# A change to a kernel

A Trainium2 kernel in Tile for eight cores. Each change is traced through the code before it is run; then its result is given, and at the end why.

## The inputs

From the reference program:

~~~python
kernel_name = 'mk_sandwich_d1_jaxref_r4_0ccf14'
_drawn_inputs = setup_float32
def setup_float32(seed: int=0):
    np.random.seed(seed)
    _w = jnp.asarray
    def _L0_attn_setup():
        import jax, jax.numpy as jnp
        import numpy as np
        HIDDEN = 256
        NUM_HEAD = 16
        HEAD_DIM = HIDDEN // NUM_HEAD
        B, S = (2, 512)
        key = jax.random.key(0)
        ks = jax.random.split(key, 9)
        std = 1.0 / np.sqrt(HIDDEN)
        x = jax.random.normal(ks[0], (B, S, HIDDEN), dtype=jnp.float32)
        Wq = jax.random.normal(ks[1], (HIDDEN, HIDDEN), dtype=jnp.float32) * std
        Wk = jax.random.normal(ks[2], (HIDDEN, HIDDEN), dtype=jnp.float32) * std
        Wv = jax.random.normal(ks[3], (HIDDEN, HIDDEN), dtype=jnp.float32) * std
        Wo = jax.random.normal(ks[4], (HIDDEN, HIDDEN), dtype=jnp.float32) * std
        bq = jax.random.normal(ks[5], (HIDDEN,), dtype=jnp.float32) * std
        bk = jax.random.normal(ks[6], (HIDDEN,), dtype=jnp.float32) * std
        bv = jax.random.normal(ks[7], (HIDDEN,), dtype=jnp.float32) * std
        bo = jax.random.normal(ks[8], (HIDDEN,), dtype=jnp.float32) * std
        return {'x': x, 'Wq': Wq, 'bq': bq, 'Wk': Wk, 'bk': bk, 'Wv': Wv, 'bv': bv, 'Wo': Wo, 'bo': bo}
    _L0_attn_in = _L0_attn_setup()
    def _L0_ffn_setup():
        import jax, jax.numpy as jnp
        import numpy as np
        HIDDEN = 256
        INTER = 1024
        key = jax.random.key(0)
        k1, k2, k3, k4, k5 = jax.random.split(key, 5)
        hidden_states = jax.random.normal(k1, (4, 512, HIDDEN), dtype=jnp.float32)
        W1 = jax.random.normal(k2, (HIDDEN, INTER), dtype=jnp.float32) * (1.0 / np.sqrt(HIDDEN))
        b1 = jax.random.normal(k3, (INTER,), dtype=jnp.float32) * 0.02
        W2 = jax.random.normal(k4, (INTER, HIDDEN), dtype=jnp.float32) * (1.0 / np.sqrt(INTER))
        b2 = jax.random.normal(k5, (HIDDEN,), dtype=jnp.float32) * 0.02
        return {'hidden_states': hidden_states, 'W1': W1, 'b1': b1, 'W2': W2, 'b2': b2}
    _L0_ffn_in = _L0_ffn_setup()
    _d = {'L0_attn_x': _L0_attn_in['x'], 'L0_attn_Wq': _L0_attn_in['Wq'], 'L0_attn_bq': _L0_attn_in['bq'], 'L0_attn_Wk': _L0_attn_in['Wk'], 'L0_attn_bk': _L0_attn_in['bk'], 'L0_attn_Wv': _L0_attn_in['Wv'], 'L0_attn_bv': _L0_attn_in['bv'], 'L0_attn_Wo': _L0_attn_in['Wo'], 'L0_attn_bo': _L0_attn_in['bo'], 'L0_ffn_W1': _L0_ffn_in['W1'], 'L0_ffn_b1': _L0_ffn_in['b1'], 'L0_ffn_W2': _L0_ffn_in['W2'], 'L0_ffn_b2': _L0_ffn_in['b2']}
    _x0 = _d['L0_attn_x']
    _d['L0_attn_x'] = jax.random.normal(jax.random.fold_in(jax.random.key(0), 1), (1, 4096, 256), dtype=_x0.dtype)
    del _x0
    return _d
def setup_float32(seed=0):
    import zlib
    import numpy as np
    out = dict(_drawn_inputs(seed))
    spreads = {}
    factors = {'L0_attn_bk': 8.0, 'L0_ffn_b1': 4.787, 'L0_ffn_b2': 3.454}
    for name, (base, spread) in spreads.items():
        noise = np.random.default_rng([zlib.crc32(name.encode()), seed]).standard_normal(out[name].shape)
        drawn = base * np.exp(spread * noise) if base else spread * noise
        out[name] = jnp.asarray(drawn.astype(out[name].dtype))
    for name, factor in factors.items():
        out[name] = (out[name] * factor).astype(out[name].dtype)
    return out
def setup_inputs():
    return {k: jnp.asarray(v).astype(jnp.bfloat16) for k, v in setup_float32(0).items()}
~~~

## The kernel

This version passes the check below.

~~~python
import numpy as np
import concourse.bass as bass
import concourse.tile as tile
from concourse import mybir
BF = mybir.dt.bfloat16
F32 = mybir.dt.float32
ALU = mybir.AluOpType
ACTF = mybir.ActivationFunctionType
NCH = 4
ORDER = [3, 0, 1, 2]
EPS = 1e-5
GROUPS = [list(range(8))]
def input_shard_spec():
    return {}
def _consts():
    import ml_dtypes
    ident = np.eye(128, dtype=np.float32).astype(ml_dtypes.bfloat16)
    p = np.arange(128)
    par = np.stack([(p // 16) % 2 == 0, (p // 16) % 2 == 1], 1).astype(np.float32).astype(ml_dtypes.bfloat16)
    di = np.arange(16)
    mask = np.stack([(8 * di[None, :] + r >= p[:, None]) for r in range(8)], 0)
    mask = mask.transpose(1, 0, 2).astype(np.float32).astype(ml_dtypes.bfloat16)
    return ident, par, mask
DIAG = [
    [(0, 0), (1, 0)],
    [(0, 1), (1, 1), (0, 6)],
    [(0, 2), (1, 2), (0, 4)],
    [(0, 3), (1, 3), (0, 5), (1, 5)],
]
DIAG_HALF = [(1, 4), (1, 6), (0, 7), (1, 7)]
def make_sets(c):
    banks = []
    full = [[(0, t, 0, 128), (1, t, 0, 128)] for t in range(8 * c)]
    diag = [[(b, 8 * c + e, 16 * e, 128 - 16 * e) for b, e in row] for row in [DIAG_HALF] + DIAG]
    for us in (full + diag[1:] + diag[:1] if c == ORDER[0] else diag + full):
        for j in range(4):
            banks.append((j, us, sum(2 * u[3] for u in us)))
    sets, cur = [], []
    for bk_ in banks:
        if len(cur) == 3 or (cur and cur[0][2] != bk_[2]):
            sets.append(cur)
            cur = []
        cur.append(bk_)
    sets.append(cur)
    return sets
def kernel(tc, ins, outs):
    nc = tc.nc
    x = ins["L0_attn_x"]
    out = outs[0]
    ident_np, par_np, mask_np = _consts()
    ident_d = nc.inline_tensor(ident_np, name="c_ident")
    par_d = nc.inline_tensor(par_np, name="c_par")
    mask_d = nc.inline_tensor(mask_np, name="c_mask")
    from contextlib import ExitStack
    with ExitStack() as st:
        cp = st.enter_context(tc.sbuf_pool(name="cp", bufs=1))
        wp = st.enter_context(tc.sbuf_pool(name="wp", bufs=2))
        pp = st.enter_context(tc.sbuf_pool(name="pp", bufs=10))
        ps = st.enter_context(tc.psum_pool(name="ps", bufs=1))
        st.enter_context(tc.manual_schedule())
        xf = x[0]
        xk_v = xf.rearrange("(g i p) d -> g p i d", i=4, p=128)
        xo_v = xf.rearrange("(g r p) d -> g p r d", r=8, p=128)
        xq_v = xf.rearrange("(c p r) d -> c p r d", p=128, r=8)
        xk = [cp.tile([128, 4, 256], BF, name=f"xk{g}") for g in range(2)]
        xo = cp.tile([128, 3, 256], BF, name="xo")
        xq = cp.tile([128, NCH, 256], BF, name="xq")
        ident = cp.tile([128, 128], BF, name="ident")
        wk = cp.tile([128, 2, 256], BF, name="wk")
        wq = cp.tile([128, 2, 256], BF, name="wq")
        wv = cp.tile([128, 2, 256], BF, name="wv")
        bk = cp.tile([128, 2], BF, name="bk")
        par = cp.tile([128, 2], BF, name="par")
        brow = cp.tile([128, 512], BF, name="brow")
        ones0 = cp.tile([128, 512], BF, name="ones0")
        bvB = cp.tile([128, 256], BF, name="bvB")
        mask = cp.tile([128, 16], BF, name="mask")
        epsT = cp.tile([128, 1], F32, name="epsT")
        neghalf = cp.tile([128, 8], F32, name="neghalf")
        scr = cp.tile([128, 2], F32, name="scr")
        c0 = ORDER[0]
        pidA = nc.scalar.partition_id()
        nc.sync.dma_start(out=xk[0][:, 0:1, :], in_=xk_v[0, :, 0:1, :])
        nc.sync.dma_start(out=xk[0][:, 1:4, :], in_=xk_v[0, :, 1:4, :])
        nc.scalar.dma_start(out=xq[:, c0, :].unsqueeze(1), in_=xq_v[c0, :, bass.ds(pidA, 1), :])
        nc.sync.dma_start(out=ident[:], in_=ident_d[:])
        nc.scalar.dma_start(out=xo[:, 0, :].unsqueeze(1), in_=xo_v[1, :, bass.ds(pidA, 1), :])
        nc.sync.dma_start(out=wk[:], in_=ins["L0_attn_Wk"].rearrange("(k p) n -> p k n", p=128))
        nc.sync.dma_start(out=wq[:], in_=ins["L0_attn_Wq"].rearrange("(k p) n -> p k n", p=128))
        nc.vector.memset(epsT[:], EPS)
        nc.vector.memset(brow[:], 0.0)
        nc.vector.memset(ones0[:], 0.0)
        nc.vector.memset(ones0[0:1, :], 1.0)
        nc.sync.dma_start(out=brow[0:1, 0:256], in_=ins["L0_attn_bk"][:].unsqueeze(0))
        nc.sync.dma_start(out=brow[0:1, 256:512], in_=ins["L0_attn_bq"][:].unsqueeze(0))
        nc.sync.dma_start(out=par[:], in_=par_d[:])
        nc.sync.dma_start(out=bk[:], in_=ins["L0_attn_bk"].rearrange("(b p) -> p b", p=128))
        nc.sync.dma_start(out=wv[:], in_=ins["L0_attn_Wv"].rearrange("(k p) n -> p k n", p=128))
        nc.sync.dma_start(out=bvB[:], in_=ins["L0_attn_bv"][:].partition_broadcast(128))
        nc.sync.dma_start(out=xk[1][:], in_=xk_v[1])
        pid = nc.sync.partition_id()
        for G in (1, 2):
            nc.sync.dma_start(out=xo[:, G, :].unsqueeze(1), in_=xo_v[G + 1, :, bass.ds(pid, 1), :])
        for c in ORDER[1:]:
            nc.sync.dma_start(out=xq[:, c, :].unsqueeze(1), in_=xq_v[c, :, bass.ds(pid, 1), :])
        nc.sync.dma_start(out=mask[:].unsqueeze(1), in_=mask_d[:, bass.ds(pid, 1), :])
        V = [cp.tile([128, 4, 16, 32], BF, name=f"V{g}") for g in range(2)]
        KT = [cp.tile([128, 2, 512], BF, name=f"KT{g}") for g in range(2)]
        KVo = [cp.tile([128, 768], BF, name=f"KVo{G}") for G in range(3)]
        KVg = [cp.tile([128, 8, 768], BF, name=f"KVg{G}") for G in range(3)]
        Y = [cp.tile([128, 256], BF, name=f"Y{c}") for c in range(NCH)]
        every = [cp.tile([128, 8, 256], BF, name=f"E{c}") for c in range(NCH)]
        OnT = [cp.tile([128, 16, 32], BF, name=f"OnT{i}") for i in range(2)]
        Qz = {c: cp.tile([128, 2, 2, 128], BF, name=f"Qz{c}") for c in range(NCH)}
        parf = cp.tile([128, 2], F32, name="parf")
        wo = cp.tile([128, 4, 256], BF, name="wo")
        w1 = cp.tile([128, 2, 1024], BF, name="w1")
        w2 = cp.tile([128, 8, 256], BF, name="w2")
        b1p = cp.tile([128, 1024], BF, name="b1p")
        b2p = cp.tile([128, 256], BF, name="b2p")
        def ktile(t, r, b):
            if t < 8:
                return KT[t // 4][r, b, (t % 4) * 128:(t % 4 + 1) * 128]
            return KVg[t // 8 - 1][r, t % 8, b * 128:(b + 1) * 128]
        def vtile(t, head):
            if t < 8:
                return V[t // 4][:, t % 4, head, :]
            return KVg[t // 8 - 1][:, t % 8, 256 + 32 * head:288 + 32 * head]
        def vo(G):
            return KVo[G][:, 256:768].rearrange("p (h d) -> p h d", d=32)
        cc = st.enter_context(tc.collective(
            replica_groups=GROUPS, shared_outs=[k[:] for k in KVg] + [e[:] for e in every], sems=3 + NCH))
        nc.gpsimd.memset(neghalf[:], -0.5)
        nc.gpsimd.memset(vo(0)[:, :, 16:32], 1.0)
        nc.gpsimd.memset(V[0][:, :, :, 16:32], 1.0)
        def rstd(mv, i0, n, tag):
            rs = wp.tile([128, n], F32, tag="rs" + tag, name="rs")
            nc.gpsimd.tensor_scalar(out=rs[:], in0=mv[:, i0:i0 + n, 1], scalar1=EPS, scalar2=None, op0=ALU.add)
            nc.gpsimd.tensor_tensor(out=rs[:], in0=rs[:], in1=neghalf[:, 0:n], op=ALU.pow)
            return rs
        def rstd_sqrt(mv, i0, n, tag):
            rs = wp.tile([128, n], F32, tag="rs" + tag, name="rs")
            nc.scalar.activation(rs[:], mv[:, i0:i0 + n, 1], ACTF.Sqrt, bias=epsT[:])
            return rs
        def bnst(stt, srcs, i0=0):
            for i, src in enumerate(srcs):
                nc.vector.bn_stats(stt[:, i0 + i, :], src)
        def bnag(mv, stt, n, i0=0):
            for i in range(n):
                nc.vector.bn_aggr(mv[:, i0 + i, :], stt[:, i0 + i, :])
        def stats(srcs, mv):
            stt = wp.tile([128, 4, 6], F32, tag="stt", bufs=4, name="stt")
            bnst(stt, srcs)
            bnag(mv, stt, len(srcs))
        def norm(out_, src, mv, rs, i):
            nc.vector.tensor_scalar(out=out_, in0=src, scalar1=mv[:, i, 0:1], scalar2=rs[:, i:i + 1],
                                    op0=ALU.subtract, op1=ALU.mult)
        def mbank():
            return ps.tile([128, 512], F32, tag="m", bufs=1, name="mbank")
        def transposes(dst, xn, n):
            for i in range(n):
                for k in range(2):
                    nc.tensor.transpose(dst[:, k, i * 128:(i + 1) * 128],
                                        xn[:, i, k * 128:(k + 1) * 128], ident[:])
        def vproj(pv, xT, i):
            for k in range(2):
                nc.tensor.matmul(pv, lhsT=xT[:, k, i * 128:(i + 1) * 128], rhs=wv[:, k, :],
                                 start=(k == 0), stop=(k == 1))
        def vevac(dst, pv):
            n = dst.shape[1] if len(dst.shape) == 4 else None
            bv = bvB[:].rearrange("p (h d) -> p h d", d=16)
            if n is None:
                nc.vector.tensor_tensor(out=dst, in0=pv.rearrange("p (h d) -> p h d", d=16), in1=bv, op=ALU.add)
            else:
                nc.vector.tensor_tensor(out=dst, in0=pv.rearrange("p i (h d) -> p i h d", d=16),
                                        in1=bv.unsqueeze(1).to_broadcast([128, n, 16, 16]), op=ALU.add)
        def kproj(pk, xT, b, n0, n):
            for k in range(2):
                nc.tensor.matmul(pk, lhsT=wk[:, k, b * 128:(b + 1) * 128], rhs=xT[:, k, n0:n0 + n],
                                 start=(k == 0), stop=(k == 1))
        def kprojb(pk, xT, n0, n):
            for b in range(2):
                for k in range(2):
                    nc.tensor.matmul(pk[:, b, :], lhsT=wk[:, k, b * 128:(b + 1) * 128], rhs=xT[:, k, n0:n0 + n],
                                     start=(k == 0), stop=False)
                nc.tensor.matmul(pk[:, b, :], lhsT=brow[:, b * 128:(b + 1) * 128], rhs=ones0[:, 0:n],
                                 start=False, stop=True)
        readyK, readyV, readyQ = set(), set(), set()
        def send(G):
            inc = cc.remote_dma_broadcast_einops(KVg[G][:], KVo[G][:], remote_sem=cc.sems[G], repeat="R p f -> S p R f")
            cc.wait_inc(cc.sems[G], inc, acquire=[KVg[G][:]])
            readyK.update(range(8 * G + 8, 8 * G + 16))
            readyV.update(range(8 * G + 8, 8 * G + 16))
        nc.scalar.activation(scr[:, 0:1], epsT[:], ACTF.Sqrt)
        warm = ps.tile([128, 512], F32, tag="o", bufs=1, name="warm")
        def warmup(n):
            for _ in range(n):
                nc.tensor.matmul(warm[:], lhsT=ones0[:, 0:128], rhs=ones0[:], start=True, stop=True)
        warmup(10)
        stA = wp.tile([128, 5, 6], F32, tag="stA", bufs=1, name="stA")
        mvA = wp.tile([128, 4, 2], F32, tag="mvA", bufs=1, name="mvA")
        mvQ = wp.tile([128, 1, 2], F32, tag="mvQ", bufs=1, name="mvQ")
        xnA = wp.tile([128, 2, 256], BF, tag="xnA", bufs=1, name="xnA")
        xnB = wp.tile([128, 3, 256], BF, tag="xnB", bufs=1, name="xnB")
        bnst(stA, [xk[0][:, i, :] for i in range(4)])
        bnag(mvA, stA, 4)
        rsA = rstd_sqrt(mvA, 0, 4, "A")
        nc.vector.bn_stats(stA[:, 4, :], xq[:, c0, :])
        nc.vector.bn_aggr(mvQ[:, 0, :], stA[:, 4, :])
        rsQ = rstd_sqrt(mvQ, 0, 1, "Q")
        nc.scalar.activation(scr[:, 1:2], rsQ[:], ACTF.Exp)
        nc.vector.reciprocal(rsA[:], rsA[:])
        norm(xnA[:, 0, :], xk[0][:, 0, :], mvA, rsA, 0)
        nc.vector.reciprocal(rsQ[:], rsQ[:])
        norm(xnA[:, 1, :], xq[:, c0, :], mvQ, rsQ, 0)
        norm(xnB[:, 0, :], xk[0][:, 1, :], mvA, rsA, 1)
        SA = ps.tile([128, 3, 512], F32, tag="s", bufs=2, name="SA")
        SB = ps.tile([128, 3, 512], F32, tag="s", bufs=2, name="SB")
        ptA = SA[:, 0, :].bitcast(BF)[:, 0:512].rearrange("p (k f) -> p k f", k=2)
        transposes(ptA, xnA, 2)
        xTA = wp.tile([128, 2, 256], BF, tag="xTA", bufs=1, name="xTA")
        nc.vector.tensor_copy(xTA[:], ptA)
        pkA = SA[:, 1, 0:256].rearrange("p (b f) -> p b f", b=2)
        pqA = SA[:, 2, 0:256].rearrange("p (b f) -> p b f", b=2)
        for b in range(2):
            for k in range(2):
                nc.tensor.matmul(pqA[:, b, :], lhsT=wq[:, k, b * 128:(b + 1) * 128], rhs=xTA[:, k, 128:256],
                                 start=(k == 0), stop=False)
            nc.tensor.matmul(pqA[:, b, :], lhsT=brow[:, 256 + b * 128:384 + b * 128], rhs=ones0[:, 0:128],
                             start=False, stop=True)
        kprojb(pkA, xTA, 0, 128)
        for i in (1, 2):
            norm(xnB[:, i, :], xk[0][:, 1 + i, :], mvA, rsA, 1 + i)
        nc.gpsimd.tensor_copy(parf[:], par[:])
        nc.scalar.activation(Qz[c0][:, 0, :, :], pqA, ACTF.Copy, scale=parf[:, 0:1])
        nc.vector.tensor_scalar(out=Qz[c0][:, 1, :, :], in0=pqA, scalar1=parf[:, 1:2], scalar2=None, op0=ALU.mult)
        nc.scalar.copy(KT[0][:, :, 0:128], pkA)
        readyK.add(0)
        readyQ.add(c0)
        def prologue_B():
            ptB = SB[:, 0, :].bitcast(BF)[:, 0:768].rearrange("p (k f) -> p k f", k=2)
            transposes(ptB, xnB, 3)
            xTB = wp.tile([128, 2, 384], BF, tag="xTB", bufs=1, name="xTB")
            nc.vector.tensor_copy(xTB[:], ptB)
            for b in range(2):
                kproj(SB[:, 1 + b, 0:384], xTB, b, 0, 384)
                nc.vector.tensor_scalar(out=KT[0][:, b, 128:512], in0=SB[:, 1 + b, 0:384], scalar1=bk[:, b:b + 1],
                                        scalar2=None, op0=ALU.add)
            readyK.update((1, 2, 3))
            return xTB
        def background(xTB):
            mvC = wp.tile([128, 5, 2], F32, tag="mvC", bufs=1, name="mvC")
            stC = wp.tile([128, 5, 6], F32, tag="stC", bufs=1, name="stC")
            xnC1 = wp.tile([128, 2, 256], BF, tag="xnC1", bufs=1, name="xnC1")
            xnC2 = wp.tile([128, 3, 256], BF, tag="xnC2", bufs=1, name="xnC2")
            src = [xo[:, 0, :]] + [xk[1][:, i, :] for i in range(4)]
            bnst(stC, src[0:2])
            bnag(mvC, stC, 2)
            rsC1 = rstd(mvC, 0, 2, "C1")
            bnst(stC, src[2:5], 2)
            bnag(mvC, stC, 3, 2)
            rsC2 = rstd(mvC, 2, 3, "C2")
            for i in range(2):
                norm(xnC1[:, i, :], src[i], mvC, rsC1, i)
            mbV = ps.tile([128, 512], F32, tag="o", bufs=1, name="mbV")
            pv = mbV[:].rearrange("p (i n) -> p i n", i=2)
            vproj(pv[:, 0, :], xTA, 0)
            vproj(pv[:, 1, :], xTB, 0)
            vevac(V[0][:, 0:2, :, 0:16], pv)
            readyV.update((0, 1))
            yield
            pt = mbank()[:].bitcast(BF)[:, 0:512].rearrange("p (k f) -> p k f", k=2)
            transposes(pt, xnC1, 2)
            xTC1 = wp.tile([128, 2, 256], BF, tag="xTC1", bufs=1, name="xTC1")
            nc.vector.tensor_copy(xTC1[:], pt)
            for i in range(3):
                nc.vector.tensor_scalar(out=xnC2[:, i, :], in0=src[2 + i], scalar1=mvC[:, 2 + i, 0:1],
                                        scalar2=rsC2[:, i:i + 1], op0=ALU.subtract, op1=ALU.mult)
            yield
            pkt = mbank()
            pk = pkt[:].rearrange("p (b f) -> p b f", b=2)
            kprojb(pk, xTC1, 0, 256)
            pvt = ps.tile([128, 512], F32, tag="o", bufs=1, name="pvt")
            pv = pvt[:].rearrange("p (i n) -> p i n", i=2)
            for i in range(2):
                vproj(pv[:, i, :], xTC1, i)
            nc.vector.tensor_copy(KVo[0][:, 0:256].rearrange("p (b f) -> p b f", b=2), pk[:, :, 0:128])
            vevac(vo(0)[:, :, 0:16], pv[:, 0, :])
            send(0)
            nc.vector.tensor_copy(KT[1][:, :, 0:128], pk[:, :, 128:256])
            readyK.add(4)
            nc.gpsimd.memset(V[1][:, :, :, 16:32], 1.0)
            pt = mbank()[:].bitcast(BF)[:, 0:768].rearrange("p (k f) -> p k f", k=2)
            transposes(pt, xnC2, 3)
            xTC2 = wp.tile([128, 2, 384], BF, tag="xTC2", bufs=1, name="xTC2")
            nc.vector.tensor_copy(xTC2[:], pt)
            yield
            pk = mbank()
            kproj(pk[:, 0:384], xTC2, 0, 0, 384)
            nc.vector.tensor_scalar(out=KT[1][:, 0, 128:512], in0=pk[:, 0:384], scalar1=bk[:, 0:1],
                                    scalar2=None, op0=ALU.add)
            pk = ps.tile([128, 512], F32, tag="o", bufs=1, name="pk2")
            kproj(pk[:, 0:384], xTC2, 1, 0, 384)
            vevac(V[1][:, 0, :, 0:16], pv[:, 1, :])
            readyV.add(4)
            nc.vector.tensor_scalar(out=KT[1][:, 1, 128:512], in0=pk[:, 0:384], scalar1=bk[:, 1:2],
                                    scalar2=None, op0=ALU.add)
            readyK.update((5, 6, 7))
            yield
            pv = mbank()[:].rearrange("p (i n) -> p i n", i=2)
            for i in range(2):
                vproj(pv[:, i, :], xTB, 1 + i)
            vevac(V[0][:, 2:4, :, 0:16], pv)
            readyV.update((2, 3))
            yield
            mvD = wp.tile([128, 2, 2], F32, tag="mvD", bufs=1, name="mvD")
            xnD = wp.tile([128, 2, 256], BF, tag="xnD", bufs=1, name="xnD")
            stats([xo[:, 1 + i, :] for i in range(2)], mvD)
            rsD = rstd(mvD, 0, 2, "D")
            yield
            pv = mbank()[:].rearrange("p (i n) -> p i n", i=2)
            for i in range(2):
                vproj(pv[:, i, :], xTC2, i)
            vevac(V[1][:, 1:3, :, 0:16], pv)
            readyV.update((5, 6))
            for G in (1, 2):
                nc.gpsimd.memset(vo(G)[:, :, 16:32], 1.0)
            for i in range(2):
                norm(xnD[:, i, :], xo[:, 1 + i, :], mvD, rsD, i)
            yield
            mb = mbank()
            pt = mb[:].bitcast(BF)[:, 0:512].rearrange("p (k f) -> p k f", k=2)
            transposes(pt, xnD, 2)
            xTD = wp.tile([128, 2, 256], BF, tag="xTD", bufs=1, name="xTD")
            vproj(mb[:, 256:512], xTC2, 2)
            nc.vector.tensor_copy(xTD[:], pt)
            vevac(V[1][:, 3, :, 0:16], mb[:, 256:512])
            readyV.add(7)
            yield
            pk = mbank()[:].rearrange("p (b f) -> p b f", b=2)
            for b in range(2):
                kproj(pk[:, b, :], xTD, b, 0, 256)
            for b in range(2):
                for G in (1, 2):
                    nc.vector.tensor_scalar(out=KVo[G][:, b * 128:(b + 1) * 128],
                                            in0=pk[:, b, (G - 1) * 128:G * 128], scalar1=bk[:, b:b + 1],
                                            scalar2=None, op0=ALU.add)
            yield
            pv = mbank()[:].rearrange("p (i n) -> p i n", i=2)
            for i in range(2):
                vproj(pv[:, i, :], xTD, i)
            for G in (1, 2):
                vevac(vo(G)[:, :, 0:16], pv[:, G - 1, :])
                send(G)
            yield
            late_loads()
            cs = ORDER[1:]
            mv = wp.tile([128, 3, 2], F32, tag="mvq", bufs=1, name="mvq")
            xn = wp.tile([128, 3, 256], BF, tag="xnq", bufs=1, name="xnq")
            stats([xq[:, c, :] for c in cs], mv)
            rs = rstd(mv, 0, 3, "q")
            yield
            for i, c in enumerate(cs):
                norm(xn[:, i, :], xq[:, c, :], mv, rs, i)
            yield
            pt = mbank()[:].bitcast(BF)[:, 0:768].rearrange("p (k f) -> p k f", k=2)
            transposes(pt, xn, 3)
            xT = wp.tile([128, 2, 384], BF, tag="xTq", bufs=1, name="xTq")
            nc.vector.tensor_copy(xT[:], pt)
            yield
            for b in range(2):
                pq = mbank()
                for k in range(2):
                    nc.tensor.matmul(pq[:, 0:384], lhsT=wq[:, k, b * 128:(b + 1) * 128], rhs=xT[:, k, :],
                                     start=(k == 0), stop=False)
                nc.tensor.matmul(pq[:, 0:384], lhsT=brow[:, 256 + b * 128:384 + b * 128], rhs=ones0[:, 0:384],
                                 start=False, stop=True)
                for i, c in enumerate(cs):
                    for q in range(2):
                        nc.vector.tensor_scalar(out=Qz[c][:, q, b, :], in0=pq[:, i * 128:(i + 1) * 128],
                                                scalar1=parf[:, q:q + 1], scalar2=None, op0=ALU.mult)
                yield
                yield
            readyQ.update(cs)
        def late_loads():
            nc.gpsimd.memset(wo[:], 0.0)
            for i in range(2):
                nc.gpsimd.memset(OnT[i][:, :, 16:32], 0.0)
                nc.gpsimd.memset(OnT[i][:, :, 16:17], 1.0)
            nc.gpsimd.memset(b1p[:], 0.0)
            nc.gpsimd.memset(b2p[:], 0.0)
            wo_v = ins["L0_attn_Wo"].rearrange("(b j q d) n -> j b d q n", b=2, j=4, q=2)
            for j in range(4):
                for b in range(2):
                    nc.sync.dma_start(out=wo[32 * j:32 * j + 16, 2 * b:2 * b + 2, :], in_=wo_v[j, b])
            nc.sync.dma_start(out=wo[16:17, 0, :], in_=ins["L0_attn_bo"][:].unsqueeze(0))
            nc.sync.dma_start(out=w1[:], in_=ins["L0_ffn_W1"].rearrange("(k p) n -> p k n", p=128))
            nc.sync.dma_start(out=w2[:], in_=ins["L0_ffn_W2"].rearrange("(k p) n -> p k n", p=128))
            nc.sync.dma_start(out=b1p[0:1, :], in_=ins["L0_ffn_b1"][:].unsqueeze(0))
            nc.sync.dma_start(out=b2p[0:1, :], in_=ins["L0_ffn_b2"][:].unsqueeze(0))
        def scores(c, s):
            S = ps.tile([128, 3, 512], F32, tag="s", bufs=2, name="S")
            offs = [0] * len(s)
            nu = max(len(us) for _, us, _ in s)
            assert c in readyQ
            for k in range(nu):
                for i, (j, us, _) in enumerate(s):
                    if k >= len(us):
                        continue
                    b, t, q0, w = us[k]
                    assert t in readyK, t
                    r = slice(32 * j, 32 * j + 32)
                    nc.tensor.matmul(
                        S[:, i, offs[i]:offs[i] + 2 * w],
                        lhsT=ktile(t, r, b),
                        rhs=Qz[c][r, :, b, q0:q0 + w],
                        start=True, stop=True, tile_position=(32 * j, 0))
                    offs[i] += 2 * w
            return S
        def exps(c, s, S):
            w = s[0][2]
            P = pp.tile([128, 3, 512], BF, tag="P", name="P")
            nc.scalar.activation(P[:, 0:len(s), 0:w], S[:, 0:len(s), 0:w], ACTF.Exp, scale=0.25)
            i = 0
            while i < len(s):
                us = s[i][1]
                n = 1
                while i + n < len(s) and s[i + n][1] == us:
                    n += 1
                off = 0
                runs = []
                for b, t, q0, w_ in us:
                    if t < 8 * c:
                        off += 2 * w_
                        continue
                    if runs and runs[-1][2] == w_:
                        runs[-1][1] += 2
                    else:
                        runs.append([off, 2, w_])
                    off += 2 * w_
                for o, cnt, w_ in runs:
                    ap = P[:, i:i + n, o:o + cnt * w_].rearrange("p n (m w) -> p n m w", w=w_)[:, :, :, 0:16]
                    nc.vector.tensor_tensor(
                        out=ap, in0=ap,
                        in1=mask[:].unsqueeze(1).unsqueeze(1).to_broadcast([128, n, cnt, 16]),
                        op=ALU.mult)
                i += n
            return P
        OTs, started = {}, set()
        def pv_row(c, row, last):
            if c not in OTs:
                OTs[c] = ps.tile([128, 4, 128], F32, tag="o", bufs=1, name="OT")
            OT = OTs[c]
            off = 0
            for b, t, q0, w in row[0][2]:
                assert t in readyV, t
                for q in range(2):
                    for j, (P, i, us) in enumerate(row):
                        nc.tensor.matmul(
                            OT[32 * j:32 * j + 32, 2 * b + q, q0:q0 + w],
                            lhsT=vtile(t, 8 * b + 2 * j + q),
                            rhs=P[:, i, off + q * w:off + (q + 1) * w],
                            start=((c, j) not in started), stop=last,
                            tile_position=(0, 32 * j), skip_group_check=True)
                        started.add((c, j))
                off += 2 * w
        nfront = [0]
        def front(c, OT):
            ot = wp.tile([128, 16, 32], F32, tag="ot", name="ot")
            nc.vector.transpose(out=ot[:].rearrange("p b d -> p (b d)"), in_=OT[:].rearrange("p g q -> p (g q)"))
            rc = wp.tile([128, 16], F32, tag="rc", name="rc")
            nc.vector.reciprocal(rc[:], ot[:, :, 16])
            onT = OnT[nfront[0] % 2]
            nfront[0] += 1
            nc.vector.tensor_tensor(out=onT[:, :, 0:16], in0=ot[:, :, 0:16],
                                    in1=rc[:].unsqueeze(2).to_broadcast([128, 16, 16]), op=ALU.mult)
            On = wp.tile([128, 4, 128], BF, tag="On", name="On")
            nc.vector.transpose(out=On[:].rearrange("p g q -> p (g q)"), in_=onT[:].rearrange("p b d -> p (b d)"))
            return On
        def epilogue_gen(c, On, tail):
            if tail:
                S1 = ps.tile([128, 3, 512], F32, tag="s", bufs=2, name="S1")
                S2 = ps.tile([128, 3, 512], F32, tag="s", bufs=2, name="S2")
                wm = mbank()
                tb = {"a": S1[:, 0, :], "t": S1[:, 1, :], "f0": S2[:, 0, :], "f1": S2[:, 1, :], "g": S2[:, 2, :]}
                def bank(name):
                    return tb[name]
                def warm_(n):
                    for _ in range(n):
                        nc.tensor.matmul(wm[:], lhsT=ones0[:, 0:128], rhs=ones0[:], start=True, stop=True)
                nc.scalar.activation(scr[:, 0:1], epsT[:], ACTF.Sqrt)
            else:
                def bank(name):
                    return mbank()[:]
                def warm_(n):
                    pass
            def rs_of(mv):
                if not tail:
                    return rstd(mv, 0, 1, "e")
                return rstd_sqrt(mv, 0, 1, "e")
            def rs_fin(rs):
                if tail:
                    nc.vector.reciprocal(rs[:], rs[:])
            def ln_res(p, res, out_):
                mv = wp.tile([128, 1, 2], F32, tag="mve", name="mve")
                stats([p], mv)
                rs = rs_of(mv)
                pm = wp.tile([128, 256], F32, tag="pm", name="pm")
                nc.vector.tensor_scalar(out=pm[:], in0=p, scalar1=mv[:, 0, 0:1], scalar2=None, op0=ALU.subtract)
                rs_fin(rs)
                nc.vector.scalar_tensor_tensor(out=out_, in0=pm[:], scalar=rs[:, 0:1], in1=res,
                                               op0=ALU.mult, op1=ALU.add)
            warm_(8)
            yield
            yield
            pa = bank("a")[:, 0:256]
            for g in range(4):
                nc.tensor.matmul(pa, lhsT=On[:, g, :], rhs=wo[:, g, :], start=(g == 0), stop=(g == 3))
            x1 = wp.tile([128, 256], F32, tag="x1", name="x1")
            ln_res(pa, xq[:, c, :], x1[:])
            mv = wp.tile([128, 1, 2], F32, tag="mve", name="mve")
            stats([x1[:]], mv)
            rs = rs_of(mv)
            rs_fin(rs)
            hn = wp.tile([128, 1, 256], BF, tag="hn", name="hn")
            norm(hn[:, 0, :], x1[:], mv, rs, 0)
            warm_(11)
            for _ in range(4):
                yield
            pt = bank("t").bitcast(BF)[:, 0:256].rearrange("p (k f) -> p k f", k=2)
            transposes(pt, hn, 1)
            hT = wp.tile([128, 2, 128], BF, tag="hT", name="hT")
            nc.vector.tensor_copy(hT[:], pt)
            if not tail:
                yield
                yield
            a1 = wp.tile([128, 8, 128], BF, tag="a1", name="a1")
            pfs = {}
            def ffn1_bias(h):
                pfs[h] = bank(f"f{h}").rearrange("p (m q) -> p m q", q=128)
                for m in range(4):
                    mm = 4 * h + m
                    nc.tensor.matmul(pfs[h][:, m, :], lhsT=b1p[:, mm * 128:(mm + 1) * 128], rhs=ones0[:, 0:128],
                                     start=(m == 0), stop=False, skip_group_check=True)
            if tail:
                ffn1_bias(0)
                ffn1_bias(1)
            for h in range(2):
                if not tail:
                    ffn1_bias(h)
                pf = pfs[h]
                for m in range(4):
                    mm = 4 * h + m
                    for k in range(2):
                        nc.tensor.matmul(pf[:, m, :], lhsT=w1[:, k, mm * 128:(mm + 1) * 128],
                                         rhs=hT[:, k, :], start=False, stop=(m == 3 and k == 1),
                                         skip_group_check=True)
                    if m == 1 and not tail:
                        yield
                    if m % 2 == 1:
                        if tail and m == 1:
                            nc.scalar.activation(a1[:, mm - 1:mm + 1, :], pf[:, m - 1:m + 1, :], ACTF.Relu)
                        elif tail:
                            nc.vector.tensor_scalar(out=a1[:, mm - 1:mm + 1, :], in0=pf[:, m - 1:m + 1, :],
                                                    scalar1=0.0, scalar2=None, op0=ALU.max)
                if not tail:
                    nc.vector.tensor_scalar(out=a1[:, 4 * h:4 * h + 4, :], in0=pf, scalar1=0.0, scalar2=None,
                                            op0=ALU.max)
                    yield
            pg = bank("g")[:, 0:256]
            nc.tensor.matmul(pg, lhsT=ones0[:, 0:128], rhs=b2p[:], start=True, stop=False)
            for m in range(8):
                nc.tensor.matmul(pg, lhsT=a1[:, m, :], rhs=w2[:, m, :], start=False, stop=(m == 7))
                if m == 3:
                    yield
            ln_res(pg, x1[:], Y[c][:])
            inc = cc.remote_dma_broadcast_einops(every[c][:], Y[c][:], remote_sem=cc.sems[3 + c],
                                                 repeat="R p f -> S p R f")
            cc.wait_inc(cc.sems[3 + c], inc, acquire=[every[c][:]])
            nc.sync.dma_start(
                out=out[0].rearrange("(c p r) d -> c p r d", p=128, r=8)[c], in_=every[c][:])
            yield
        allsets = []
        for c in ORDER:
            L = make_sets(c)
            allsets += [(c, s, i == len(L) - 1) for i, s in enumerate(L)]
        N = len(allsets)
        S = {0: scores(allsets[0][0], allsets[0][1])}
        xTB = prologue_B()
        bgs = [background(xTB)]
        banks, rows = [], []
        hold = -1
        def bg_step():
            while bgs:
                try:
                    next(bgs[0])
                    return
                except StopIteration:
                    bgs.pop(0)
        for n in range(N):
            c, s, last = allsets[n]
            if n + 1 < N:
                c1, s1, _ = allsets[n + 1]
                while c1 not in readyQ or any(u[1] not in readyK for b_ in s1 for u in b_[1]):
                    print("forced", n)
                    bg_step()
                S[n + 1] = scores(c1, s1)
            P = exps(c, s, S.pop(n))
            avail = 0
            for i, r_ in enumerate(rows):
                if r_[3] + (1 if any(u[3] < 128 or u[1] >= 8 * r_[0] for u in r_[1][0][2]) else 0) < n:
                    avail = i + 1
                else:
                    break
            for i, (j, us, _) in enumerate(s):
                banks.append((P, i, us))
                if len(banks) == 4:
                    rows.append((c, banks, last and i == len(s) - 1, n))
                    banks = []
            bg_step()
            if n == N - 1:
                avail = len(rows)
            if n >= hold and (avail >= 3 or n == N - 1 or (avail and rows[avail - 1][2])):
                for _ in range(avail):
                    c_, row, last_, _ = rows.pop(0)
                    while any(u[1] not in readyV for u in row[0][2]):
                        print("forcedV", n)
                        bg_step()
                    pv_row(c_, row, last_)
                    if last_:
                        bgs.append(epilogue_gen(c_, front(c_, OTs[c_]), n == N - 1))
                        hold = n + 2
                        break
        while bgs:
            bg_step()
~~~

## The check

Each version is built for the chip and then run in the instruction-level simulator with its race detector on. The run must end, and the outputs must be finite and agree with the reference within bounds. A version can fail by a data race, a semaphore race, a deadlock, NaN or inf, wrong values, a read of memory that it has not written, or a refusal by the build. The simulator fills memory that was never written with NaN and refuses most reads of bytes that still belong to an earlier tile. Tile gives a tile its slot at its first write; tiles of one tag take their slots in the order in which the code first writes them, while other ready work may be reordered; a deadlock over slots is found when the kernel is built.

## Change 1, to the kernel above

~~~diff
--- before.py
+++ after.py
@@ -116,6 +116,7 @@
         wo = cp.tile([128, 4, 256], BF, name="wo")
         w1 = cp.tile([128, 2, 1024], BF, name="w1")
         w2 = cp.tile([128, 8, 256], BF, name="w2")
+        zeros = cp.tile([128, 32], BF, name="zeros")
         b1p = cp.tile([128, 1024], BF, name="b1p")
         b2p = cp.tile([128, 256], BF, name="b2p")
         def ktile(t, r, b):
@@ -133,6 +134,17 @@
         nc.gpsimd.memset(neghalf[:], -0.5)
         nc.gpsimd.memset(vo(0)[:, :, 16:32], 1.0)
         nc.gpsimd.memset(V[0][:, :, :, 16:32], 1.0)
+        nc.gpsimd.memset(b1p[:], 0.0)
+        nc.gpsimd.memset(wo[:], 0.0)
+        nc.gpsimd.tensor_copy(parf[:], par[:])
+        nc.gpsimd.memset(V[1][:, :, :, 16:32], 1.0)
+        for G in (1, 2):
+            nc.gpsimd.memset(vo(G)[:, :, 16:32], 1.0)
+        for i in range(2):
+            nc.gpsimd.memset(OnT[i][:, :, 16:32], 0.0)
+            nc.gpsimd.memset(OnT[i][:, :, 16:17], 1.0)
+        nc.gpsimd.memset(b2p[:], 0.0)
+        nc.gpsimd.memset(zeros[:], 0.0)
         def rstd(mv, i0, n, tag):
             rs = wp.tile([128, n], F32, tag="rs" + tag, name="rs")
             nc.gpsimd.tensor_scalar(out=rs[:], in0=mv[:, i0:i0 + n, 1], scalar1=EPS, scalar2=None, op0=ALU.add)
@@ -208,7 +220,7 @@
         nc.vector.bn_stats(stA[:, 4, :], xq[:, c0, :])
         nc.vector.bn_aggr(mvQ[:, 0, :], stA[:, 4, :])
         rsQ = rstd_sqrt(mvQ, 0, 1, "Q")
-        nc.scalar.activation(scr[:, 1:2], rsQ[:], ACTF.Exp)
+        nc.scalar.activation(scr[:, 1:2], epsT[:], ACTF.Exp)
         nc.vector.reciprocal(rsA[:], rsA[:])
         norm(xnA[:, 0, :], xk[0][:, 0, :], mvA, rsA, 0)
         nc.vector.reciprocal(rsQ[:], rsQ[:])
@@ -218,6 +230,7 @@
         SB = ps.tile([128, 3, 512], F32, tag="s", bufs=2, name="SB")
         ptA = SA[:, 0, :].bitcast(BF)[:, 0:512].rearrange("p (k f) -> p k f", k=2)
         transposes(ptA, xnA, 2)
+        warmup(2)
         xTA = wp.tile([128, 2, 256], BF, tag="xTA", bufs=1, name="xTA")
         nc.vector.tensor_copy(xTA[:], ptA)
         pkA = SA[:, 1, 0:256].rearrange("p (b f) -> p b f", b=2)
@@ -231,15 +244,15 @@
         kprojb(pkA, xTA, 0, 128)
         for i in (1, 2):
             norm(xnB[:, i, :], xk[0][:, 1 + i, :], mvA, rsA, 1 + i)
-        nc.gpsimd.tensor_copy(parf[:], par[:])
+        ptB = SB[:, 0, :].bitcast(BF)[:, 0:768].rearrange("p (k f) -> p k f", k=2)
+        transposes(ptB, xnB, 3)
+        warmup(1)
         nc.scalar.activation(Qz[c0][:, 0, :, :], pqA, ACTF.Copy, scale=parf[:, 0:1])
         nc.vector.tensor_scalar(out=Qz[c0][:, 1, :, :], in0=pqA, scalar1=parf[:, 1:2], scalar2=None, op0=ALU.mult)
         nc.scalar.copy(KT[0][:, :, 0:128], pkA)
         readyK.add(0)
         readyQ.add(c0)
         def prologue_B():
-            ptB = SB[:, 0, :].bitcast(BF)[:, 0:768].rearrange("p (k f) -> p k f", k=2)
-            transposes(ptB, xnB, 3)
             xTB = wp.tile([128, 2, 384], BF, tag="xTB", bufs=1, name="xTB")
             nc.vector.tensor_copy(xTB[:], ptB)
             for b in range(2):
@@ -289,7 +302,6 @@
             send(0)
             nc.vector.tensor_copy(KT[1][:, :, 0:128], pk[:, :, 128:256])
             readyK.add(4)
-            nc.gpsimd.memset(V[1][:, :, :, 16:32], 1.0)
             pt = mbank()[:].bitcast(BF)[:, 0:768].rearrange("p (k f) -> p k f", k=2)
             transposes(pt, xnC2, 3)
             xTC2 = wp.tile([128, 2, 384], BF, tag="xTC2", bufs=1, name="xTC2")
@@ -323,8 +335,6 @@
                 vproj(pv[:, i, :], xTC2, i)
             vevac(V[1][:, 1:3, :, 0:16], pv)
             readyV.update((5, 6))
-            for G in (1, 2):
-                nc.gpsimd.memset(vo(G)[:, :, 16:32], 1.0)
             for i in range(2):
                 norm(xnD[:, i, :], xo[:, 1 + i, :], mvD, rsD, i)
             yield
@@ -383,12 +393,6 @@
                 yield
             readyQ.update(cs)
         def late_loads():
-            nc.gpsimd.memset(wo[:], 0.0)
-            for i in range(2):
-                nc.gpsimd.memset(OnT[i][:, :, 16:32], 0.0)
-                nc.gpsimd.memset(OnT[i][:, :, 16:17], 1.0)
-            nc.gpsimd.memset(b1p[:], 0.0)
-            nc.gpsimd.memset(b2p[:], 0.0)
             wo_v = ins["L0_attn_Wo"].rearrange("(b j q d) n -> j b d q n", b=2, j=4, q=2)
             for j in range(4):
                 for b in range(2):
@@ -452,6 +456,10 @@
                 OTs[c] = ps.tile([128, 4, 128], F32, tag="o", bufs=1, name="OT")
             OT = OTs[c]
             off = 0
+            if (c, 0) in started:
+                for _ in range(2):
+                    nc.tensor.matmul(OT[0:32, :, :].rearrange("p g q -> p (g q)"), lhsT=zeros[:], rhs=ones0[:],
+                                     start=False, stop=False, tile_position=(0, 0), skip_group_check=True)
             for b, t, q0, w in row[0][2]:
                 assert t in readyV, t
                 for q in range(2):
@@ -482,7 +490,9 @@
                 S1 = ps.tile([128, 3, 512], F32, tag="s", bufs=2, name="S1")
                 S2 = ps.tile([128, 3, 512], F32, tag="s", bufs=2, name="S2")
                 wm = mbank()
-                tb = {"a": S1[:, 0, :], "t": S1[:, 1, :], "f0": S2[:, 0, :], "f1": S2[:, 1, :], "g": S2[:, 2, :]}
+                S3 = ps.tile([128, 512], F32, tag="o", bufs=1, name="S3")
+                tb = {"a": S1[:, 0, :], "t": S1[:, 1, :], "f0": S1[:, 2, :], "f1": S2[:, 0, :], "f2": S2[:, 1, :],
+                      "f3": S2[:, 2, :], "g": S3[:]}
                 def bank(name):
                     return tb[name]
                 def warm_(n):
@@ -510,7 +520,7 @@
                 rs_fin(rs)
                 nc.vector.scalar_tensor_tensor(out=out_, in0=pm[:], scalar=rs[:, 0:1], in1=res,
                                                op0=ALU.mult, op1=ALU.add)
-            warm_(8)
+            warm_(6)
             yield
             yield
             pa = bank("a")[:, 0:256]
@@ -535,37 +545,36 @@
                 yield
                 yield
             a1 = wp.tile([128, 8, 128], BF, tag="a1", name="a1")
+            nq = 4 if tail else 2
+            mq = 8 // nq
             pfs = {}
             def ffn1_bias(h):
-                pfs[h] = bank(f"f{h}").rearrange("p (m q) -> p m q", q=128)
-                for m in range(4):
-                    mm = 4 * h + m
+                pfs[h] = bank(f"f{h}")[:, 0:mq * 128].rearrange("p (m q) -> p m q", q=128)
+                for m in range(mq):
+                    mm = mq * h + m
                     nc.tensor.matmul(pfs[h][:, m, :], lhsT=b1p[:, mm * 128:(mm + 1) * 128], rhs=ones0[:, 0:128],
                                      start=(m == 0), stop=False, skip_group_check=True)
             if tail:
-                ffn1_bias(0)
-                ffn1_bias(1)
-            for h in range(2):
+                for h in range(nq):
+                    ffn1_bias(h)
+            for h in range(nq):
                 if not tail:
                     ffn1_bias(h)
                 pf = pfs[h]
-                for m in range(4):
-                    mm = 4 * h + m
+                for m in range(mq):
+                    mm = mq * h + m
                     for k in range(2):
                         nc.tensor.matmul(pf[:, m, :], lhsT=w1[:, k, mm * 128:(mm + 1) * 128],
-                                         rhs=hT[:, k, :], start=False, stop=(m == 3 and k == 1),
+                                         rhs=hT[:, k, :], start=False, stop=(m == mq - 1 and k == 1),
                                          skip_group_check=True)
                     if m == 1 and not tail:
                         yield
-                    if m % 2 == 1:
-                        if tail and m == 1:
-                            nc.scalar.activation(a1[:, mm - 1:mm + 1, :], pf[:, m - 1:m + 1, :], ACTF.Relu)
-                        elif tail:
-                            nc.vector.tensor_scalar(out=a1[:, mm - 1:mm + 1, :], in0=pf[:, m - 1:m + 1, :],
-                                                    scalar1=0.0, scalar2=None, op0=ALU.max)
+                dst = a1[:, mq * h:mq * (h + 1), :]
+                if tail and h % 2 == 0:
+                    nc.scalar.activation(dst, pf, ACTF.Relu)
+                else:
+                    nc.vector.tensor_scalar(out=dst, in0=pf, scalar1=0.0, scalar2=None, op0=ALU.max)
                 if not tail:
-                    nc.vector.tensor_scalar(out=a1[:, 4 * h:4 * h + 4, :], in0=pf, scalar1=0.0, scalar2=None,
-                                            op0=ALU.max)
                     yield
             pg = bank("g")[:, 0:256]
             nc.tensor.matmul(pg, lhsT=ones0[:, 0:128], rhs=b2p[:], start=True, stop=False)
@@ -589,7 +598,7 @@
         xTB = prologue_B()
         bgs = [background(xTB)]
         banks, rows = [], []
-        hold = -1
+        hold = 5
         def bg_step():
             while bgs:
                 try:
@@ -620,8 +629,9 @@
             bg_step()
             if n == N - 1:
                 avail = len(rows)
-            if n >= hold and (avail >= 3 or n == N - 1 or (avail and rows[avail - 1][2])):
-                for _ in range(avail):
+            if n >= hold:
+                take = avail if n == N - 1 else min(avail, 1 if len(rows) < 5 else 2)
+                for _ in range(take):
                     c_, row, last_, _ = rows.pop(0)
                     while any(u[1] not in readyV for u in row[0][2]):
                         print("forcedV", n)
~~~

### Trace

1. Hunks in order.
- New SBUF tile `zeros` [128, 32] BF in `cp`.
- GpSimd memsets of `b1p`, `wo`, `V[1]`, `vo(1)`, `vo(2)`, `OnT`, `b2p` and the `parf` copy move to the front; `zeros` gets a memset.
- The Exp table preload reads `epsT` instead of `rsQ`.
- `warmup(2)` and `warmup(1)` write the tile `warm` (tag "o").
- `ptB` and its transposes leave `prologue_B` and come ahead of the `Qz[c0]` evacuation.
- The old memsets are removed from `background` and `late_loads`.
- `pv_row` gains two zero matmuls into `OT[0:32]`.
- The tail takes `S3` (tag "o") and the names f0 to f3 and g; `warm_(8)` becomes `warm_(6)`.
- FFN1 is split into `nq` parts of `mq` blocks.
- `hold = 5`, and a new `take` rule for pv rows.

2. Moved memsets: does each still precede the other writers and readers of its bytes?
- `b1p`, `b2p` and `wo` are filled by GpSimd, then partly by DMAs in `late_loads`, which is emitted later. Tile orders these as write after write on the same tile.
- `V[1][..., 16:32]`, `vo(G)[..., 16:32]` and `OnT[i][..., 16:17]` keep their values, and `send(G)` comes later in the code.
- All these tiles are created above the `cc` block, so the names exist.
- `parf` reads `par`, whose sync DMA is issued earlier and waits for nothing on GpSimd. The GpSimd queue may stall there but cannot cycle.
- `parf` is written before both of its `Qz[c0]` readers.

3. The preload `activation(scr[:, 1:2], epsT[:], Exp)` stays after both `rstd_sqrt` activations on ScalarE. `epsT` is memset by VectorE earlier, and Exp(1e-5) is finite. `scr` is never read, so the values are unaffected.

4. Extra warmups and tag "o".
- `warm` is first written by `warmup(10)`; the two new calls write it again.
- The next tile of the tag is `mbV` in `background`, which starts only at the bg step of n = 0, after both calls. Its slot waits on TensorE's own earlier writes, so no cycle arises.
- `ones0` is wholly memset, so the operands are finite.

5. Tag "s" order after the move of `ptB`.
- First writes now run SA (`ptA`), SB (`ptB`), then S[0] in SA's slot and S[1] in SB's.
- `ptB` needs `xnB` 0 to 2. Slot 0 is normalised before `ptA`, and `for i in (1, 2): norm(...)` stands just before the transposes.
- S[0] needs SA released, which takes the `Qz[c0]` evacuations and `nc.scalar.copy(KT[0]...)`. Those wait on pqA and pkA matmuls already queued on TensorE ahead of `ptB`.
- `prologue_B` still reads `ptB` through the closure, and S[1] is emitted after all SB readers. The chain has no loop.

6. The zero matmuls.
- `lhsT=zeros[:]` is [128, 32], the right operand `ones0[:]` is [128, 512], and the output is 32 partitions by 512 fp32: one full bank, quadrant 0.
- The shape and tile position match the pv matmul at j = 0 (K = 128, 32 columns, position (0, 0)), so no second row tile appears.
- `zeros` is filled before its first read and 0 · 1 is exact.
- The guard `(c, 0) in started` makes the first pair come at row 1, after the start matmul of row 0.

7. Could these matmuls corrupt accumulation where row 0 covers only part of the bank?
- For c = 3 row 0 is `(0, 0, 0, 128), (1, 0, 0, 128)`, and all four groups g are written, so zero is added.
- For c = 0, 1, 2 the first row is `DIAG_HALF`: (1,4) covers q from 64, (1,6) from 96, (0,7) and (1,7) from 112. Other columns hold stale data with clear bits.
- The Trainium skill's PSUM page states that a matmul without `first_mm` overwrites where the bit is clear and adds where it is set. The stale columns become 0 with the bit set, written columns gain 0, and a later pv matmul then adds to 0, which equals the overwrite it made before.
- Quadrants 1 to 3 are not touched. No later start in quadrant 0 occurs for the same c, so no bits are lost.

8. The new row schedule and the ten P slots.
- All banks are 512 wide except the four half banks of each c. Set counts are 40, 8, 18 and 29, so N = 95.
- For c = 3, row 0 completes at n = 1, row 1 at 2, row 2 at 3, row 3 at 5, row 4 at 6, row 5 at 7.
- At n = 5 four rows are queued and one is taken (row 0). At n = 6 row 1 goes, at n = 7 row 2, at n = 9 row 4. P(10) needs P(0), freed by row 0 at n = 5; P(11) needs P(1), freed at n = 6.
- Arrival is 0.75 row per trip and departure up to 1, so the backlog falls to one or two rows.
- The last row of c = 3 completes at n = 39, is masked, and goes at n = 41; `hold = 43`. For c = 0, rows complete at 41, 43, 44, 45 and 47, and the last goes at n = 49. Nothing near ten P tiles is live.

9. Does `hold = 5` disturb V readiness or tag "o"?
- bg steps give V 0, 1 at n = 0, V 4 at n = 3, V 2, 3 at n = 4, V 5, 6 at n = 6, V 7 at n = 7. Row t goes at about n = 5 + t, later than each.
- `pvt` and `pk2` are used at n = 2 and 3, before OT's first write at n = 5.
- At N - 1 `take = avail = len(rows)`. Only c = 2 rows remain, since its 29 sets leave c = 1's last row long gone, so the break cannot strand rows.
- `front` reads OT before the next c writes its OT at n + 2 or later.

10. Epilogues sharing `bgs`.
- A non-tail epilogue takes about 14 steps. The c = 3 one, begun at n = 42, ends near 55; c = 0's is queued at 49.
- `On` has two buffers and the third `front` is near n = 67, after c = 3's `On` has been read. `OnT` alternates likewise.

11. Tail.
- S1 is written first (a, t, f0), then S2 (f1, f2, f3), so tag order holds. S3 follows OT of c = 2, whose reader `front` is already emitted. Banks: 6 + 1 + 1 = 8.
- With `nq = 4, mq = 2`: h = 0 covers blocks 0, 1 and h = 3 covers 6, 7. The slice `[:, 0:256]` becomes [128, 2, 128], matching `a1[:, 2h:2h+2, :]`. Bias m = 0 starts the bank; m = 1 lands on clear bits.
- Non-tail: `nq = 2, mq = 4`, names f0 and f1 go to `mbank()`, and the VectorE max is kept through the `else`.
- ScalarE takes f0 and f2, VectorE f1 and f3, each in its own bank, and all eight blocks of `a1` are written before `pg` reads them.

12. Space grows by one 64-byte row. PSUM is unchanged.

13. Forecast. No fault was met. The riskiest new access is the zero matmul over columns of OT not yet written; it closes on `start=False` after the earlier start of the same quadrant, with overwrite on clear bits. What is left is an unseen builder rule about that accumulation. The version should pass.

Verdict before the run: it passes the check (chance of passing: 88 in 100).

### Result

The version passed the check.

## Why change 1 passed

A near version deadlocked:

~~~text
concourse.bass_interp.DeadlockException: Deadlock detected!
Tile OT_379 (needed by I-380, InstMatmult from kernel.py::467) is waiting for a slot of tag 'o' of pool 'ps' (bufs=1); all of that tag's slots are held by pvt_360.
If the tiles on a line above must be live at the same time, raise bufs= for their tag or give some of them another tag.
Core 0, ins I-381, InstMatmult from kernel.py::467 deadlocked waiting for instruction I-380, InstMatmult from kernel.py::467 to start in instruction I-381
Core 0, ins I-382, InstMatmult from kernel.py::467 deadlocked waiting for instruction I-380, InstMatmult from kernel.py::467 to start in instruction I-382
[cut]
~~~

From that version to this one:

~~~diff
--- before.py
+++ after.py
@@ -243,9 +243,9 @@
                              start=False, stop=True)
         kprojb(pkA, xTA, 0, 128)
+        for i in (1, 2):
+            norm(xnB[:, i, :], xk[0][:, 1 + i, :], mvA, rsA, 1 + i)
         ptB = SB[:, 0, :].bitcast(BF)[:, 0:768].rearrange("p (k f) -> p k f", k=2)
         transposes(ptB, xnB, 3)
         warmup(1)
-        for i in (1, 2):
-            norm(xnB[:, i, :], xk[0][:, 1 + i, :], mvA, rsA, 1 + i)
         nc.scalar.activation(Qz[c0][:, 0, :, :], pqA, ACTF.Copy, scale=parf[:, 0:1])
         nc.vector.tensor_scalar(out=Qz[c0][:, 1, :, :], in0=pqA, scalar1=parf[:, 1:2], scalar2=None, op0=ALU.mult)
@@ -599,5 +599,5 @@
         bgs = [background(xTB)]
         banks, rows = [], []
-        hold = -1
+        hold = 5
         def bg_step():
             while bgs:
~~~

The easiest place to break is the single slot of tag `o`. `pvt` and `pk2` use it in `background`, then `OT` holds it from its first write until `front` reads it.

Recounted, the third background step runs at n = 2 and writes `pvt`; its last reader, `vevac(V[1][:, 0, :, 0:16], pv[:, 1, :])`, is emitted in the fourth, at n = 3. Row 0 completes at n = 1. The new `take` accepts one available row, so `hold = -1` would start `OT` at n = 2. `hold = 5` moves it to n = 5, past `pvt` and `pk2`.

The near run's message says `OT_379` waits for `pvt_360`. The likely loop: the OT matmul waits for that `vevac`; VectorE first issues the `tensor_scalar` into `KT[1][:, 0, 128:512]`, which needs a `kproj` queued on TensorE behind OT. The deciding rule, one slot reused in order of first writes, comes from `bufs=1`, the check's text and the message. The build finds it, so nothing reaches a chip.

In the earlier kernel `hold = -1` was harmless because `avail >= 3` is first met at n = 4.

The other differing lines put `norm` before `transposes(ptB, xnB, 3)`; reversed, the transposes precede two of the `xnB` writes. That fault alone was not run.

The trace in hindsight. The forecast was right. Step 9 decided it: "`pvt` and `pk2` are used at n = 2 and 3, before OT's first write at n = 5" recounts correctly and closes the loop that the near version met. Step 5 closed the other difference by placing the two `norm` calls before the `ptB` transposes. Step 8's row and set counts (95 sets, row 0 at n = 5) hold on recount. Step 13 called the zero matmul the riskiest access, although the slot order was the place a small edit broke, and left open "an unseen builder rule", a guess; the pass settles it for the builder and simulator only. Whether the chip accepts the zero matmul is not run.

To carry over. When a change alters when rows are consumed, recount the trip at which a long-held tile of a `bufs=1` tag is first written, and check that every earlier tile of that tag has had its last reader emitted by then.
